# A change to a kernel

A Trainium2 kernel in raw Bass. Each change is traced through the code before it is run; then its result is given, and at the end why.

## The inputs

From the reference program:

~~~python
kernel_name = 'mk_decoder_preln_d4_seqx_r8_b6c9bd'
~~~

The reference program's inputs, by name, type and shape:

~~~text
x: float32 [16, 64, 256]
ctx_512: float32 [16, 64, 64]
L0_attn_Wq: float32 [192, 256]
L0_attn_Wk: float32 [192, 256]
L0_attn_Wv: float32 [384, 256]
L0_attn_Wb: float32 [6, 256]
L0_attn_Wa: float32 [6, 256]
L0_attn_A_log: float32 [6]
L0_attn_dt_bias: float32 [6]
L0_attn_conv_wq: float32 [192, 4]
L0_attn_conv_wk: float32 [192, 4]
L0_attn_conv_wv: float32 [384, 4]
L0_attn_Wg: float32 [384, 256]
L0_attn_norm_w: float32 [64]
L0_attn_Wo: float32 [256, 384]
L0_ffn_gate_w: float32 [256, 8]
L0_ffn_fc1_w: float32 [8, 256, 256]
L0_ffn_fc1_b: float32 [8, 256]
L0_ffn_fc2_w: float32 [8, 256, 256]
L0_ffn_fc2_b: float32 [8, 256]
L0_ffn_alpha: float32 [8]
L1_attn_Wa: float32 [64, 256]
L1_attn_ba: float32 [64]
L1_attn_Wb: float32 [64, 256]
L1_attn_bb: float32 [64]
L1_attn_Wout: float32 [256, 64]
L1_attn_bout: float32 [256]
L1_xattn_Wq: float32 [2048, 256]
L1_xattn_w_kc_q: float32 [16, 128, 192]
L1_xattn_w_kc_kv: float32 [16, 128, 64]
L1_xattn_W_qr: float32 [16, 192, 64]
L1_xattn_W_kr: float32 [16, 64, 64]
L1_xattn_Wo: float32 [256, 2048]
L1_ffn_Wg: float32 [8, 256, 256]
L1_ffn_Wu: float32 [8, 256, 256]
L1_ffn_Wd: float32 [8, 256, 256]
L1_ffn_Ga: float32 [2, 256, 64]
L1_ffn_Gb: float32 [2, 64, 256]
L1_ffn_Ua: float32 [2, 256, 64]
L1_ffn_Ub: float32 [2, 64, 256]
L1_ffn_Da: float32 [2, 256, 64]
L1_ffn_Db: float32 [2, 64, 256]
L1_ffn_Wr: float32 [256, 8]
L1_ffn_temperature: float32 [1]
L2_attn_Wq: float32 [16, 256, 16]
L2_attn_bq: float32 [16, 16]
L2_attn_Wk: float32 [16, 256, 16]
L2_attn_bk: float32 [16, 16]
L2_attn_Wv: float32 [16, 256, 16]
L2_attn_bv: float32 [16, 16]
L2_attn_Wo: float32 [256, 256]
L2_attn_bo: float32 [256]
L2_xattn_Wq: float32 [2048, 256]
L2_xattn_w_kc_q: float32 [16, 128, 192]
L2_xattn_w_kc_kv: float32 [16, 128, 64]
L2_xattn_W_qr: float32 [16, 192, 64]
L2_xattn_W_kr: float32 [16, 64, 64]
L2_xattn_Wo: float32 [256, 2048]
L2_ffn_weight: float32 [256, 256]
L2_ffn_scale: float32 [256]
L2_ffn_expert_masks: float32 [32, 256, 256]
L2_ffn_router_w: float32 [32, 256]
L3_attn_Wq_a: float32 [256, 192]
L3_attn_q_norm_w: float32 [192]
L3_attn_Wq_b: float32 [192, 3072]
L3_attn_Wk_rope: float32 [256, 64]
L3_attn_Wkv_a: float32 [256, 64]
L3_attn_kv_norm_w: float32 [64]
L3_attn_Wkv_b: float32 [64, 4096]
L3_attn_Wo: float32 [2048, 256]
L3_ffn_A: float32 [8, 64, 256]
L3_ffn_Bw: float32 [8, 256, 64]
L3_ffn_Wg: float32 [8, 256]
~~~

## The kernel

This version passes the check below. Parts that the changes do not touch are left out, as marked.

~~~python
from contextlib import ExitStack, contextmanager
import concourse.bass as bass
from concourse import mybir
P = 128
BATCH, SEQ, D = 16, 64, 256
TOK = BATCH * SEQ
NT = TOK // P
KC = D // P
BANK = 512
EPS_LN = 1e-5
ALU = mybir.AluOpType
ACT = mybir.ActivationFunctionType
AX = mybir.AxisListType
F32 = mybir.dt.float32
BF16 = mybir.dt.bfloat16
# ... lines 16 to 23 stand in the diff
    def take(self, *dims, rows=P, dt=F32):
        n = 1
        for d in dims:
            n *= d
        words = (n + 1) // 2 if dt == BF16 else n
        assert self.at + words <= self.cols, (self.at, words, self.cols)
        ap = self.tensor[0:rows, self.at:self.at + words]
        self.at += words
# ... lines 32 to 38 left out
    def clear(self):
        self.at = 0
class Named:
    pass
class Kit:
    @contextmanager
    def stage(self, *names):
        nc = self.nc
        self.serial += 1
        named = {n: nc.alloc_semaphore(f"{n}_{self.serial}") for n in names}
        if self.former:
            nc.clear_and_free_semaphores(self.former)
        self.former = list(named.values())
        with nc.Block() as block:
            yield block, named
class Chain:
    def __init__(self, eng, sem):
        self.eng, self.sem, self.n = eng, sem, 0
    def step(self, ins):
        self.n += 1
        ins.then_inc(self.sem, 1)
        self.eng.wait_ge(self.sem, self.n)
    def add(self, ins):
        self.n += 1
        ins.then_inc(self.sem, 1)
    def settle(self):
        self.eng.wait_ge(self.sem, self.n)
def bc(ap, dim, n):
    lst = [list(p) for p in ap.ap]
    lst.insert(dim, [0, n])
    return bass.AP(tensor=ap.tensor, offset=ap.offset, ap=lst)
# ... lines 70 to 74 left out
        def _(sp):
            sp.dma_start(k.x, k.dram["x"].rearrange("b t d -> (b t) d").rearrange("(j p) d -> p j d", p=P)).then_inc(s["x_in"], 16)
            sp.dma_start(causal, k.dram["const_causal"]).then_inc(s["causal_in"], 16)
            sp.dma_start(k.rev, k.dram["const_rev"]).then_inc(s["x_in"], 16)
            sp.wait_ge(s["x_in"], 32)
        @block.vector
        def _(dve):
            nc.vector.memset(k.eps, EPS_LN).then_inc(s["halves"], 1)
            dve.wait_ge(s["causal_in"], 16)
            nc.vector.tensor_copy(k.causal, causal).then_inc(s["halves"], 1)
            dve.wait_ge(s["ident"], 1)
            nc.vector.tensor_copy(k.ident16, k.ident).then_inc(s["halves"], 1)
        @block.gpsimd
        def _(pool):
            nc.gpsimd.memset(k.ident, 0.0).then_inc(s["zeroed"], 1)
            pool.wait_ge(s["zeroed"], 1)
            nc.gpsimd.affine_select(out=k.ident, in_=k.ident, compare_op=ALU.not_equal, fill=1.0, base=0,
                                    pattern=[[-1, P]], channel_multiplier=1).then_inc(s["ident"], 1)
def layernorm(k, eps=EPS_LN):
    nc, x, h, hT, ps = k.nc, k.x, k.h, k.hT, k.ps
    stats, mv, std, rstd = k.nstats, k.nmv, k.nstd, k.nrstd
    with k.stage("stats", "aggr", "veps", "std", "rstd", "normed", "turned", "hT") as (block, s):
# ... lines 97 to 112 left out
        def _(pe):
            for j in range(NT):
                pe.wait_ge(s["normed"], j + 1)
                for c in range(KC):
                    at = (j % 4) * P
                    last = nc.tensor.transpose(ps[:, (j // 4) * KC + c, at:at + P], h[:, j, c * P:(c + 1) * P], k.ident)
                last.then_inc(s["turned"], 1)
        @block.scalar
        def _(act):
            act.wait_ge(s["veps"], 1)
            nc.scalar.activation(std, std, ACT.Sqrt).then_inc(s["std"], 1)
            for half in range(2):
                act.wait_ge(s["turned"], 4 * half + 4)
                for c in range(KC):
                    nc.scalar.copy(hT[:, c, half * BANK:(half + 1) * BANK], ps[:, half * KC + c, :]).then_inc(s["hT"], 1)
NORM_SEMS = ("n_stats", "n_aggr", "n_std", "n_rstd", "n_shift", "n_normed", "n_turned", "n_hT")
def norm_front(k, s, dve, i):
    nc = k.nc
    for j in (2 * i, 2 * i + 1):
        nc.vector.bn_stats(k.nstats[:, j, :], k.x[:, j, :]).then_inc(s["n_stats"], 1)
    for j in (2 * i, 2 * i + 1):
        dve.wait_ge(s["n_stats"], j + 1)
        nc.vector.bn_aggr(k.nmv[:, j, :], k.nstats[:, j, :]).then_inc(s["n_aggr"], 1)
def norm_back(k, s, dve, i):
    nc = k.nc
    pair = slice(2 * i, 2 * i + 2)
    dve.wait_ge(s["n_std"], i + 1)
    nc.vector.reciprocal(k.nrstd[:, pair], k.nstd[:, pair]).then_inc(s["n_rstd"], 1)
    dve.wait_ge(s["n_rstd"], i + 1)
    nc.vector.scalar_tensor_tensor(k.nshift[:, pair], k.nmv[:, pair, 0], -1.0, k.nrstd[:, pair], ALU.mult, ALU.mult).then_inc(s["n_shift"], 1)
def norm_root(k, s, act, i):
    nc = k.nc
    act.wait_ge(s["n_aggr"], 2 * i + 2)
    nc.scalar.activation(k.nstd[:, 2 * i:2 * i + 2], k.nmv[:, 2 * i:2 * i + 2, 1], ACT.Sqrt, bias=k.eps).then_inc(s["n_std"], 1)
def norm_scale(k, s, act, i):
    nc = k.nc
    act.wait_ge(s["n_shift"], i + 1)
    for j in (2 * i, 2 * i + 1):
        nc.scalar.activation(k.h[:, j, :], k.x[:, j, :], ACT.Identity, bias=k.nshift[:, j:j + 1],
                             scale=k.nrstd[:, j:j + 1]).then_inc(s["n_normed"], 1)
def norm_turn(k, s, pe, i, banks):
# ... lines 154 to 156 left out
    for jj in range(2):
        pe.wait_ge(s["n_normed"], 2 * i + jj + 1)
# ... lines 159 to 162 left out
def norm_copy(k, s, act, i, banks):
    nc = k.nc
    act.wait_ge(s["n_turned"], i + 1)
    nc.scalar.copy(k.hT[:, :, 2 * i * P:(2 * i + 2) * P],
                   k.ps[:, banks[i % 2], :].rearrange("p (c t) -> p c t", c=KC)).then_inc(s["n_hT"], 1)
def norm_scalar_part(k, s, act, banks):
    for i in range(NT // 2):
        norm_root(k, s, act, i)
        if i:
            norm_scale(k, s, act, i - 1)
        if i >= 2:
            norm_copy(k, s, act, i - 2, banks)
    norm_scale(k, s, act, NT // 2 - 1)
    norm_copy(k, s, act, NT // 2 - 2, banks)
    norm_copy(k, s, act, NT // 2 - 1, banks)
def load_L1_attn(k, w, sem):
    d, eng = k.dram, k.nc.sync
    w.wab = w.region.take(KC, P)
    w.wout = w.region.take(D, rows=64)
    w.bias = w.region.take(2, rows=64)
    w.bout = w.region.take(D)
    eng.dma_start(w.wab, d["L1_attn_WabT"].rearrange("(c p) s -> p c s", p=P)).then_inc(sem, 16)
    eng.dma_start(w.wout, d["L1_attn_WoutT"]).then_inc(sem, 16)
    eng.dma_start(w.bias, d["L1_attn_bab"]).then_inc(sem, 16)
    eng.dma_start(w.bout, row_on_all(d["L1_attn_bout"])).then_inc(sem, 16)
# ... lines 188 to 250 stand in the diff
    w.krep = w.region.take(2, 2, NT, SEQ)
    w.vt = w.region.take(BATCH, GQA_KV * GQA_D)
    w.gmask = w.region.take(2 * GQA_G)
    n, cols = 4, NT * SEQ
    for row in range(4):
        src = d["ctxK"][row]
        eng.dma_start(w.krep[32 * row:32 * row + 32, :, :, :, :].rearrange("p c i j t -> p (c i) (j t)"),
                      bass.AP(tensor=src.tensor, offset=src.offset, ap=[[0, GQA_G], [n * cols, GQA_D], [cols, n], [1, cols]])).then_inc(sem, 16)
    for half in range(2):
# ... lines 260 to 262 left out
def stage_gqa(k, w):
    nc, ps, x = k.nc, k.ps, k.x
# ... lines 265 to 279 left out
    with k.stage("hzero", "hd", "spread", "vzero", "vones", "vals", "scored", "maxed", "centred", "expd", "turned", "copied",
# ... lines 281 to 345 left out
        def _(act):
            def queries(u):
# ... lines 348 to 350 left out
                for b in range(2):
                    ins = nc.scalar.copy(hd[64 * b:64 * b + 64, u % 3, :, b * SEQ:(b + 1) * SEQ],
# ... lines 353 to 384 left out
        def _(dve):
# ... lines 386 to 394 left out
            def finish(u):
# ... lines 396 to 406 left out
                xv = x[:, j, :].rearrange("p (c f) -> p c f", c=2)[:, :, 64 * ip:64 * ip + 64]
# ... lines 408 to 425 left out
NH, DH = 16, 64
class Latent:
    def __init__(self, room, more, kk, kvt, pm, turned_room):
        self.kk = kk
        self.kvt = kvt
        self.pm = pm
# ... lines 432 to 440 left out
def attend(k, block, s, t, key_rows, q_of, q_hooks, scale, causal=None, turn_banks=(2, 3)):
    nc, ps, x = k.nc, k.ps, k.x
    @block.tensor
    def _(pe):
        def scores(h):
# ... lines 446 to 452 left out
            for b in range(BATCH):
                tok, at = b * SEQ, (b // 2) * SEQ
                last = nc.tensor.matmul(ps[64 * (b % 2):64 * (b % 2) + 64, 4 + hh, at:at + SEQ],
                                        q_of(h)[:, tok:tok + SEQ], t.kk[r0:r1, tok:tok + SEQ],
                                        start=causal is None, stop=True, skip_group_check=causal is not None,
                                        tile_position=(r0, 64 * (b % 2)))
# ... lines 459 to 468 left out
        def weigh(u):
# ... lines 470 to 472 left out
            for n in range(8):
                jp, b = divmod(n, 2)
# ... lines 475 to 504 left out
    def _(act):
        def copy_context(u, hh):
            act.wait_ge(s["pv"], u + 1)
            for jj in range(2):
                dst = t.ctxT[64 * hh:64 * hh + 64, u, :].rearrange("p (a j b q) -> p a j b q", j=2, b=2, q=SEQ)[:, :, jj]
                src = ps[64 * jj:64 * jj + 64, 6:8, :].rearrange("p c (a b e q) -> p (c a) b e q", a=2, b=2, e=2)[:, :, :, hh]
                nc.scalar.copy(dst, src).then_inc(s["ctx"], 1)
        for h in range(NH + 7):
# ... lines 513 to 519 left out
            if 4 <= h < NH + 4:
# ... lines 521 to 524 left out
                nc.scalar.copy(t.pT[:, (g // 2) % 2, g % 2, :, :].rearrange("p a b -> p (a b)"), ps[:, turn_banks[g % 2], :]).then_inc(s["copied"], 1)
# ... lines 526 to 536 left out
    def _(dve):
# ... lines 538 to 567 left out
        for i in range(NT // 2):
            dve.wait_ge(s["out"], i + 1)
            xv = x[:, 2 * i:2 * i + 2, :].rearrange("p a b -> p (a b)")
            nc.vector.tensor_tensor(xv, xv, ps[:, (0, 1, 4, 5)[i], :], ALU.add).then_inc(s["added"], 1)
            dve.wait_ge(s["added"], i + 1)
            norm_front(k, s, dve, i)
            norm_back(k, s, dve, i)
# ... lines 575 to 581 stand in the diff
    w.kckv = r.take(NH, DH)
    w.wo = r.take(NH, D)
    w.raw = r.take(8, DH)
    w.rope = r.take(2, DH)
    eng.dma_start(w.wq, d[L + "Wq"].rearrange("(h p) d -> p h d", p=P)).then_inc(sem, 16)
    n = 16
    if L == "L1_xattn_":
        w.kcqT = r.take(NH, 2, P, rows=96)
        eng.dma_start(w.kcqT, d[L + "kcqT"].rearrange("h (a q) p -> q h a p", a=2)).then_inc(sem, 16)
    else:
        w.kcq = r.take(NH, 192)
        eng.dma_start(w.table, d["const_rope192"]).then_inc(sem, 16)
        n = 32
        eng.dma_start(w.kcq, d[L + "w_kc_q"].rearrange("h p q -> p h q")).then_inc(sem, 16)
    for hh in range(2):
        rows = slice(64 * hh, 64 * hh + 64)
        eng.dma_start(w.qr[rows, :, :], d[L + "qrT"].rearrange("(a e) r q -> e r a q", e=2)[hh]).then_inc(sem, 16)
        eng.dma_start(w.kr[rows, :, :], d[L + "krT"].rearrange("(a e) r q -> e r a q", e=2)[hh]).then_inc(sem, 16)
        for jp in range(4):
            b0 = 4 * jp + 2 * hh
            eng.dma_start(w.raw[rows, 2 * jp:2 * jp + 2, :], d["ctx_512"][b0:b0 + 2].rearrange("b t d -> t b d")).then_inc(sem, 16)
    eng.dma_start(w.kckv, d[L + "w_kc_kv"].rearrange("h p q -> p h q")).then_inc(sem, 16)
# ... lines 604 to 616 stand in the diff
            def first_products(g):
                if g >= 2:
                    pe.wait_ge(s["c1s"], g - 1)
                for a in range(2):
                    for i in range(4):
                        h = 4 * g + i
                        r = slice(64 * (h % 2), 64 * (h % 2) + 64)
# ... lines 624 to 626 left out
                last.then_inc(s["c1"], 1)
            def output_products(g):
                if g:
                    pe.wait_ge(s["pms"], g)
                for i in range(4):
                    h = 4 * g + i
                    last = nc.tensor.matmul(ps[64 * (h % 2):64 * (h % 2) + 64, 2, (i // 2) * D:(i // 2 + 1) * D],
                                            w.kckv[:, h, :], w.wo[:, h, :], start=True, stop=True,
                                            tile_position=(0, 64 * (h % 2)))
                last.then_inc(s["pm"], 1)
# ... lines 637 to 675 stand in the diff
                last = nc.tensor.transpose(ps[:, 6 + n // 4, (n % 4) * P:(n % 4 + 1) * P],
                                           kvd[:, n, :, :].rearrange("p a d -> p (a d)"), k.ident)
            last.then_inc(s["kkT"], 1)
# ... lines 679 to 688 stand in the diff
                act.wait_ge(s["c1"], g + 1)
                cv = c1[:, :, 4 * g:4 * g + 4, :].rearrange("p a (i e) d -> p e a i d", e=2)
                for e in range(2):
                    ins = nc.scalar.copy(cv[:, e], ps[0:96, 5 * (g % 2) + e, 0:256].rearrange("p (a i d) -> p a i d", a=2, i=2))
# ... lines 693 to 702 stand in the diff
            cos, sin = bc(w.rope[:, 0, :], 1, 8), w.rope[:, 1, :]
            for e in range(2):
                o, i = slice(32 * e, 32 * e + 32), slice(32 - 32 * e, 64 - 32 * e)
                nc.vector.tensor_tensor(tmp[:, :, o], w.raw[:, :, i], bc(sin[:, o], 1, 8), ALU.mult).then_inc(s["rope"], 1)
            dve.wait_ge(s["rope"], 2)
            nc.vector.tensor_tensor(w.raw, w.raw, cos, ALU.mult).then_inc(s["rope"], 1)
            dve.wait_ge(s["rope"], 3)
            nc.vector.tensor_tensor(w.raw, w.raw, tmp, ALU.add).then_inc(s["rope"], 1)
            dve.wait_ge(s["rope"], 4)
            nc.vector.tensor_copy(kvd, bc(w.raw, 2, 2)).then_inc(s["dup"], 1)
            dve.wait_ge(s["vzero"], 1)
# ... lines 714 to 747 stand in the diff
    with k.stage(*CORE_SEMS) as (block, s):
        def pe_q(pe, h):
            u, half = divmod(h, 2)
            if u >= 1:
                pe.wait_ge(s["q_ready"], 2 * u - 1 + half)
            for c in range(KC):
                last = nc.tensor.matmul(ps[:, half, :], nf[:, c, 2 * u:2 * u + 2, :].rearrange("p h d -> p (h d)"),
                                        k.hT[:, c, half * BANK:(half + 1) * BANK], start=c == 0, stop=c == KC - 1)
            last.then_inc(s["q_proj"], 1)
        def act_q(act, h):
# ... lines 758 to 761 left out
            nc.scalar.copy(qb[:, u % 2, half * BANK:(half + 1) * BANK], ps[:, half, :]).then_inc(s["q_ready"], 1)
# ... lines 763 to 767 left out
def stage_L2_xattn(k, w):
    nc, ps = k.nc, k.ps
    k.work.clear()
    qf = k.work.take(KC, NH, 192)
    pm = k.work.take(NH // 2, D)
    kk = k.work.take(TOK)
    kvt = k.work.take(8, 2, DH)
# ... lines 775 to 781 stand in the diff
    ro = w.region.take(2, 2, BANK, rows=96)
    sn = k.h.rearrange("p j d -> p (j d)")[0:96, 0:2 * BANK].rearrange("p (a t) -> p a t", a=2)
    swapped = ps[0:96, 0:2, :].rearrange("p a (b t) -> p a b t", t=SEQ)
    swapped = bass.AP(tensor=swapped.tensor, offset=swapped.offset + BANK,
                      ap=[list(swapped.ap[0]), [-BANK, 2]] + [list(e) for e in swapped.ap[2:]])
    with k.stage("cosed", "sined", "roped", *CORE_SEMS) as (block, s):
# ... lines 788 to 809 left out
        def dve_q(dve, v):
# ... lines 811 to 814 left out
            nc.vector.tensor_tensor(rv, ps[0:96, 0:2, :].rearrange("p a (b t) -> p a b t", t=SEQ),
                                    bc(w.table[:, 0, :, :], 2, 8), ALU.mult).then_inc(s["cosed"], 1)
            if v:
                dve.wait_ge(s["roped"], v)
            nc.vector.tensor_tensor(sn.rearrange("p a (b t) -> p a b t", t=SEQ), swapped,
                                    bc(w.table[:, 1, :, :], 2, 8), ALU.mult).then_inc(s["sined"], 1)
        def copy_q(act, v):
# ... lines 822 to 826 left out
            nc.scalar.copy(qb[r, (h // 2) % 2, half * BANK:(half + 1) * BANK], ps[r, 2, :]).then_inc(s["q_ready"], 1)
# ... lines 828 to 831 left out
        def _(pool):
            for v in range(2 * NH):
                pool.wait_ge(s["cosed"], v + 1)
                pool.wait_ge(s["sined"], v + 1)
                nc.gpsimd.tensor_tensor(ro[:, v % 2, :, :], ro[:, v % 2, :, :], sn, ALU.add).then_inc(s["roped"], 1)
# ... lines 837 to 847 left out
    w.mark = r.at
# ... lines 849 to 851 left out
    w.wo = r.take(NH, D)
    w.rope = k.fixed.take(2, DH)
# ... lines 854 to 869 left out
def stage_L3_attn(k, w):
    nc, ps = k.nc, k.ps
    k.work.clear()
    EPS = 1e-6
    pm = k.work.take(NH // 2, D)
    kk = k.work.take(TOK)
    kvt = k.work.take(8, 2, DH)
# ... lines 877 to 884 left out
    kr = qb[:, 2, :].rearrange("p (a d) -> p a d", d=DH)
    with k.stage("lat", "sq", "mean", "std", "rstd", "qn", "km", "kvn", "kra", "krb") as (block, s):
        @block.tensor
        def _(pe):
            pe.wait_ge(w.sem, w.loaded)
            for j in range(NT):
                for c in range(KC):
                    last = nc.tensor.matmul(ps[:, j, 0:384], k.hT[:, c, j * P:(j + 1) * P], w.all[:, c, :],
                                            start=c == 0, stop=c == KC - 1)
                last.then_inc(s["lat"], 1)
# ... lines 895 to 925 left out
    with k.stage("vzero", "t_qn", "t_km", "c_qn", "c_km", "c_lat", "t_kv", "nope", "noped", "pm", "pms", "kvs") as (block, s):
# ... lines 927 to 958 left out
        def _(pool):
            nc.gpsimd.memset(kvt, 0.0).then_inc(s["vzero"], 1)
        @block.scalar
        def _(act):
            for g in range(4):
                act.wait_ge(s["pm"], g + 1)
                nc.scalar.copy(pm[:, 2 * g:2 * g + 2, :].rearrange("p a d -> p (a d)"), ps[:, 7, :]).then_inc(s["pms"], 1)
        @block.vector
        def _(dve):
            for g in range(2):
                dve.wait_ge(s["t_qn"], g + 1)
                for a in range(2):
                    ins = nc.vector.tensor_scalar(qnT[:, a, g * BANK:(g + 1) * BANK], ps[0:96, 2 * g + a, :], w.qw[:, a:a + 1], None,
# ... lines 972 to 975 left out
                for jp in range(2):
                    ins = nc.vector.tensor_copy(
# ... lines 978 to 989 left out
    w.region.at = w.mark
# ... lines 991 to 1024 left out
        def _(pool):
            for v in range(2 * NH):
                q = qb[hi, (v // 2) % 3, (v % 2) * BANK:(v % 2 + 1) * BANK]
                pool.wait_ge(s["q_top"], v + 1)
                pool.wait_ge(s["cosed"], v + 1)
                pool.wait_ge(s["sined"], 2 * v + 2)
                nc.gpsimd.tensor_tensor(q, q, sn[hi, v % 2, :], ALU.add).then_inc(s["q_ready"], 1)
# ... lines 1032 to 1038 left out
def pick_first(k, chain, vals, f, sel, picked=None):
# ... lines 1040 to 1078 left out
    nc, ps, x, E = k.nc, k.ps, k.x, 8
# ... lines 1080 to 1142 left out
        def _(pool):
            for q in range(2 * E):
                pool.wait_ge(s["w_top"], q + 1)
                nc.gpsimd.tensor_tensor(w_rest[:, q % 2], half_weights(q), w_top[:, q % 2], ALU.subtract).then_inc(s["w_rest"], 1)
# ... lines 1147 to 1223 left out
    nc, ps, x, E = k.nc, k.ps, k.x, 8
# ... lines 1225 to 1279 left out
        def _(pool):
            for q in range(2 * E):
                pool.wait_ge(s["w_top"], 2 * q + 2)
                for i, t in enumerate(half_weights(q)):
                    nc.gpsimd.tensor_tensor(w_rest[:, q % 2, i], t, w_top[:, q % 2, i], ALU.subtract).then_inc(s["w_rest"], 1)
# ... lines 1285 to 1385 left out
BLOCKS = (TOK - 32) // P + 32
def stage_L2_ffn(k, w):
    nc, ps, x, h, E = k.nc, k.ps, k.x, k.h, 32
    MAGIC = 1.5 * 2 ** 23
    GROUP, LOADS, STORES, TURNED, WEIGHTS = 3, 4, 3, 3, 4
# ... lines 1391 to 1397 left out
    before, every = r.take(P, dt=BF16), r.take(P, dt=BF16)
# ... lines 1399 to 1403 left out
    table = r.take(BLOCKS, dt=I32)
# ... lines 1405 to 1413 left out
        loaded = lambda g: (s[f"slots{g % LOADS}"], 16 * (g // LOADS + 1))
# ... lines 1415 to 1539 left out
            nc.vector.tensor_scalar(table[row], passed[row], E - 1.0, float(KC * D), ALU.min, ALU.mult).then_inc(s["table"], 1)
# ... lines 1541 to 1567 left out
    nc, ps, x, E, R = k.nc, k.ps, k.x, 8, 64
# ... lines 1569 to 1604 left out
        def _(act):
            act.wait_ge(s["shifted"], 1)
            nc.scalar.activation(pr, pr, ACT.Exp).then_inc(s["exps"], 1)
            for j in range(NT):
                act.wait_ge(s["turned"], j + 1)
                if j >= 2:
                    act.wait_ge(s["y"], j - 1)
                nc.scalar.copy(lowT[:, j % 2, :], ps[:, 2 + j % 2, :]).then_inc(s["copied"], 1)
# ... lines 1613 to 1633 left out
    w.bias = r.take(3, KC)
# ... lines 1635 to 1638 left out
    eng.dma_start(w.bias, d[p + "bias"]).then_inc(sem, 16)
# ... lines 1640 to 1643 left out
    nc, ps, x = k.nc, k.ps, k.x
# ... lines 1645 to 1654 left out
        def _(pe):
            pe.wait_ge(w.sem, w.loaded)
            for i, t in enumerate((w.q, w.k)):
                for m in range(2):
                    for half in range(2):
                        for c in range(KC):
                            last = nc.tensor.matmul(ps[:, 4 * i + 2 * m + half, :], t[:, c, m * P:(m + 1) * P],
                                                    k.hT[:, c, half * BANK:(half + 1) * BANK], start=c == 0, stop=c == KC - 1)
                    last.then_inc(s["qk"], 1)
        @block.gpsimd
        def _(pool):
            pool.wait_ge(w.sem, w.loaded)
            nc.gpsimd.tensor_tensor(x, x, bc(w.bo, 1, NT), ALU.add).then_inc(s["xb"], 1)
        @block.vector
        def _(dve):
            dve.wait_ge(w.sem, w.loaded)
            for g in range(2):
                nc.vector.tensor_scalar(bk[:, g, :], w.bias[:, 1, :], w.pmask[:, g:g + 1], None, ALU.mult).then_inc(s["bk"], 1)
            for m in range(2):
                dve.wait_ge(s["qk"], m + 1)
                nc.vector.tensor_scalar(qT[:, m, :], ps[:, 2 * m:2 * m + 2, :].rearrange("p a b -> p (a b)"), w.bias[:, 0, m:m + 1], None,
                                        ALU.add).then_inc(s["copied"], 1)
        @block.scalar
        def _(act):
            act.wait_ge(w.sem, w.loaded)
            act.wait_ge(s["bk"], 2)
            for m in range(2):
                act.wait_ge(s["qk"], m + 3)
                for g in range(2):
                    nc.scalar.activation(kexp[:, m, g, :], ps[:, 4 + 2 * m:6 + 2 * m, :].rearrange("p a b -> p (a b)"), ACT.Identity,
                                         bias=bk[:, g, m:m + 1], scale=w.pmask[:, g:g + 1]).then_inc(s["copied"], 1)
# ... lines 1686 to 1689 left out
        def _(sp):
            sp.wait_ge(s["blank"], 1)
            sp.dma_start(k.sorted_in.rearrange("(b p) d -> p b d", p=P), bc(blank, 1, BLOCKS)).then_inc(s["cleared"], 16)
            sp.wait_ge(s["cleared"], 16)
# ... lines 1694 to 1757 left out
        def _(pool):
            nc.gpsimd.memset(vblk, 0.0).then_inc(s["vzero"], 1)
            nc.gpsimd.memset(blank, 0.0).then_inc(s["blank"], 1)
# ... lines 1761 to 1832 left out
    w.rows = r.take(2, NH0)
# ... lines 1834 to 1847 left out
    for half in range(2):
# ... lines 1849 to 1853 left out
def stage_L0_attn(k, w):
    nc, ps, x = k.nc, k.ps, k.x
# ... lines 1856 to 1861 left out
    mark = k.work.at, r.at
# ... lines 1863 to 1867 left out
    dst = lambda n: qk[:, n, :] if n < 4 else vf[:, n - 4, :]
# ... lines 1869 to 1922 left out
    with k.stage("z", "az", "e", "ln", "ea", "g", "sq", "ss", "lns", "rinv", "unit", "vT", "vc", "wn") as (block, s):
# ... lines 1924 to 1940 left out
        def _(pool):
            nc.gpsimd.tensor_tensor(gate.rearrange("p j (h d) -> p (j h) d", d=DV0), gate.rearrange("p j (h d) -> p (j h) d", d=DV0),
                                    bc(w.norm, 1, NT * NH0), ALU.mult).then_inc(s["wn"], 1)
        @block.scalar
        def _(act):
# ... lines 1946 to 1951 left out
            for n in (0, 2):
                for m in (n, n + 1):
# ... lines 1954 to 1956 left out
                    nc.scalar.activation(rinv[:, m % 2, :], ps[0:96, 2 * (m % 2):2 * (m % 2) + 2, :].rearrange("p a b -> p (a b)"), ACT.Ln,
                                         bias=1e-6).then_inc(s["lns"], 1)
# ... lines 1959 to 1988 left out
    k.work.at, r.at = mark
    ot = k.hT.rearrange("p c t -> p (c t)")
    o_tm = k.work.take(NT, 384)
    spare = Region(k.h.rearrange("p j d -> p (j d)"), NT * D)
# ... lines 1993 to 2008 left out
    with k.stage(*names) as (block, s):
# ... lines 2010 to 2018 left out
        def _(pe):
# ... lines 2020 to 2027 left out
            def products(h, q, bank):
                n, rows = h // 3, slice(32 * (h % 3), 32 * (h % 3) + 32)
                for j in range(NT):
                    for half, own in enumerate(halves):
                        last = nc.tensor.matmul(ps[own, bank, j * SEQ:(j + 1) * SEQ], qk[rows, 2 + n, tokens(j, half)],
                                                qk[rows, q + n, tokens(j, half)], start=True, stop=True,
                                                tile_position=(32 * (h % 3), SEQ * half))
# ... lines 2035 to 2077 left out
            def solve(h):
                pe.wait_ge(s["R"], nth(h, 5, 5))
                for j in range(NT):
                    for half, own in enumerate(halves):
                        last = nc.tensor.matmul(ps[own, 3 * (h % 2), j * DV0:(j + 1) * DV0], Rm[h % 4][own, j, :],
                                                vt[own, j, h * DV0:(h + 1) * DV0], start=True, stop=True,
                                                tile_position=(SEQ * half, SEQ * half))
# ... lines 2085 to 2253 left out
    r.at = mark[1]
    k.work.at = mark[0] + NT * 384
# ... lines 2256 to 2258 left out
    with k.stage("sq", "ss", "eps", "std", "rstd", "on", "og", "turned", "copied", "y", "added",
# ... lines 2260 to 2310 left out
        def _(pe):
# ... lines 2312 to 2324 left out
                    for c in range(3):
                        last = nc.tensor.matmul(ps[:, 4 + i % 4, 0:D], oT[:, i, c, :], w.o[:, c, :], start=c == 0, stop=c == 2)
                    last.then_inc(s["y"], 1)
            for i in range(NT // 2):
                norm_turn(k, s, pe, i, (0, 1))
def no_load(k, w, sem):
# ... lines 2331 to 2350 stand in the diff
        k.x = fixed.take(NT, D)
        k.h = fixed.take(NT, D)
        k.hT = fixed.take(KC, TOK)
        k.ident = fixed.take(P)
        k.ident16 = fixed.take(P, dt=BF16)
        k.rev = fixed.take(32)
        k.causal = fixed.take(NT * SEQ, dt=BF16)
        k.nstats, k.nmv = fixed.take(NT, 6), fixed.take(NT, 2)
        k.nstd, k.nrstd, k.nshift, k.eps = fixed.take(NT), fixed.take(NT), fixed.take(NT), fixed.take(1)
        k.sorted_in, k.sorted_out = (nc.dram_tensor(n, (BLOCKS * P, D), F32).ap() for n in ("sorted_in", "sorted_out"))
        stored = nc.alloc_semaphore("stored")
        constants(k)
        loads = {}
# ... lines 2364 to 2370 stand in the diff
        start_loads(0)
        for n, layer in enumerate(STAGES):
            start_loads(n + 1)
            rounded = ROUNDED_COLS.get(layer, 0)
            with ExitStack() as room:
                k.work = Region(room.enter_context(nc.sbuf_tensor(f"work_{n}", [P, work_cols - rounded], F32)), work_cols - rounded)
# ... lines 2377 to 2383 left out
            def _(sp):
                sp.dma_start(out.rearrange("b t d -> (b t) d").rearrange("(j p) d -> p j d", p=P), k.x).then_inc(stored, 16)
                sp.wait_ge(stored, 16)
def lay_out(inputs):
# ... lines 2388 to 2393 left out
    def rope(dim, repeat):
# ... lines 2395 to 2445 left out
    for L in ("L1_xattn_", "L2_xattn_"):
# ... lines 2447 to 2479 left out
~~~

## The check

Each version is built for the chip and then run in the instruction-level simulator with its race detector on. The run must end, and the outputs must be finite and agree with the reference within bounds. A version can fail by a data race, a semaphore race, a deadlock, NaN or inf, wrong values, a read of memory that it has not written, or a refusal by the build. The simulator fills memory that was never written with NaN and refuses most reads of bytes that still belong to an earlier tile.

## Change 1, to the kernel above

~~~diff
--- before.py
+++ after.py
@@ -16,8 +16,8 @@
 F32R = mybir.dt.float32r
 U32 = mybir.dt.uint32
 I32 = mybir.dt.int32
-W_COLS = 16384
-STAGES = list(range(12))
+W_COLS = (16256, 16776)
+STAGES = list(range(11))
 class Region:
     def __init__(self, tensor, cols):
         self.tensor, self.cols, self.at = tensor, cols, 0
@@ -188,63 +188,6 @@
     return 64
 def row_on_all(ap, n=P):
     return bass.AP(tensor=ap.tensor, offset=ap.offset, ap=[[0, n]] + [list(p) for p in ap.ap])
-def stage_L1_attn(k, w):
-    nc, ps = k.nc, k.ps
-    k.work.clear()
-    a = k.work.take(TOK, rows=64)
-    b = k.work.take(TOK, rows=64)
-    hs = k.work.take(TOK, rows=64)
-    S = 64
-    with k.stage("proj", "tanh", "cut", "scan", "out", "hb", "xh", "xs", *NORM_SEMS) as (block, s):
-        @block.tensor
-        def _(pe):
-            pe.wait_ge(w.sem, w.loaded)
-            for g in range(2):
-                for half in range(2):
-                    for c in range(KC):
-                        last = nc.tensor.matmul(ps[0:S, 2 * g + half, :], w.wab[:, c, g * S:(g + 1) * S],
-                                                k.hT[:, c, half * BANK:(half + 1) * BANK], start=c == 0, stop=c == KC - 1)
-                last.then_inc(s["proj"], 1)
-            pe.wait_ge(s["scan"], 1)
-            for j in range(NT):
-                last = nc.tensor.matmul(ps[:, 4 + j // 2, (j % 2) * D:(j % 2 + 1) * D], hs[:, j * P:(j + 1) * P],
-                                        w.wout, start=True, stop=True)
-                if j % 2:
-                    last.then_inc(s["out"], 1)
-            for i in range(NT // 2):
-                norm_turn(k, s, pe, i, (0, 1))
-        @block.scalar
-        def _(act):
-            act.wait_ge(w.sem, w.loaded)
-            for g, dst in enumerate((a, b)):
-                act.wait_ge(s["proj"], g + 1)
-                nc.scalar.activation(dst, ps[0:S, 2 * g:2 * g + 2, :].rearrange("p a b -> p (a b)"), ACT.Tanh,
-                                     bias=w.bias[:, g:g + 1]).then_inc(s["tanh"], 1)
-            norm_scalar_part(k, s, act, (0, 1))
-        @block.gpsimd
-        def _(pool):
-            pool.wait_ge(w.sem, w.loaded)
-            nc.gpsimd.tensor_tensor(k.h, k.h, bc(w.bout, 1, NT), ALU.add).then_inc(s["hb"], 1)
-            pool.wait_ge(s["hb"], 1)
-            nc.gpsimd.tensor_tensor(k.x, k.x, k.h, ALU.add).then_inc(s["xh"], 1)
-        @block.vector
-        def _(dve):
-            dve.wait_ge(s["tanh"], 1)
-            nc.vector.memset(a.rearrange("p (b t) -> p b t", t=SEQ)[:, :, 0:1], 0.0).then_inc(s["cut"], 1)
-            dve.wait_ge(s["cut"], 1)
-            dve.wait_ge(s["tanh"], 2)
-            nc.vector.tensor_tensor_scan(hs, a, b, 0.0, ALU.mult, ALU.add).then_inc(s["scan"], 1)
-            dve.wait_ge(s["xh"], 1)
-            for i in range(NT // 2):
-                dve.wait_ge(s["out"], i + 1)
-                nc.vector.tensor_tensor(k.x[:, 2 * i:2 * i + 2, :].rearrange("p a b -> p (a b)"),
-                                        k.x[:, 2 * i:2 * i + 2, :].rearrange("p a b -> p (a b)"), ps[:, 4 + i, :],
-                                        ALU.add).then_inc(s["xs"], 1)
-                dve.wait_ge(s["xs"], i + 1)
-                norm_front(k, s, dve, i)
-                if i:
-                    norm_back(k, s, dve, i - 1)
-            norm_back(k, s, dve, NT // 2 - 1)
 GQA_KV, GQA_G, GQA_D = 8, 4, 8
 def load_gqa(k, w, sem):
     d, eng = k.dram, k.nc.sync
@@ -575,7 +518,8 @@
 def load_latent_cross(k, w, sem, L):
     d, eng = k.dram, k.nc.sync
     r = w.region
-    w.table = r.take(2, 2, SEQ, rows=96)
+    if L == "L2_xattn_":
+        w.table = r.take(2, 2, SEQ, rows=96)
     w.wq = r.take(NH, D)
     w.qr = r.take(NH // 2, 192)
     w.kr = r.take(NH // 2, DH)
@@ -604,13 +548,12 @@
     eng.dma_start(w.wo, d[L + "WoT"].rearrange("(h p) d -> p h d", p=P)).then_inc(sem, 16)
     eng.dma_start(w.rope, d["const_rope64"]).then_inc(sem, 16)
     return 16 * (1 + 12 + 3) + n
-def fold_cross(k, w, t, c1, nf, qf):
+def fold_cross(k, w, t, c1, qf):
     nc, ps = k.nc, k.ps
     spare = Region(k.h.rearrange("p j d -> p (j d)"), NT * D)
     kvd = spare.take(8, 2, DH)
     tmp = spare.take(8, DH)
-    c2 = spare.take(4, DH)
-    with k.stage("vzero", "vals", "c1", "c1s", "c2", "c2s", "nf", "nfs", "pm", "pms", "qf", "qfs", "rope", "dup", "kkT", "kks") as (block, s):
+    with k.stage("vzero", "vals", "c1", "c1s", "pm", "pms", "qf", "qfs", "rope", "dup", "kkT", "kks") as (block, s):
         @block.tensor
         def _(pe):
             pe.wait_ge(w.sem, w.loaded)
@@ -637,39 +580,17 @@
             first_products(0)
             output_products(0)
             for g in range(4):
-                if nf is not None:
-                    if g < 3:
-                        first_products(g + 1)
-                    pe.wait_ge(s["c1s"], g + 1)
-                    if g:
-                        pe.wait_ge(s["c2s"], g)
-                    for i in range(4):
-                        for a in range(2):
-                            last = nc.tensor.matmul(ps[:, 3, i * DH:(i + 1) * DH], w.kcqT[:, 4 * g + i, a, :],
-                                                    c1[:, a, 4 * g + i, :], start=a == 0, stop=a == 1)
-                    last.then_inc(s["c2"], 1)
-                    if g < 3:
-                        output_products(g + 1)
-                    pe.wait_ge(s["c2s"], g + 1)
-                    if g:
-                        pe.wait_ge(s["nfs"], g)
-                    for i in range(4):
-                        for c in range(KC):
-                            last = nc.tensor.matmul(ps[:, 4, (c * 4 + i) * DH:(c * 4 + i + 1) * DH],
-                                                    w.wq[:, 4 * g + i, c * P:(c + 1) * P], c2[:, i, :], start=True, stop=True)
-                    last.then_inc(s["nf"], 1)
-                else:
-                    for i in range(4):
-                        h = 4 * g + i
-                        if h >= 2:
-                            pe.wait_ge(s["qfs"], h - 1)
-                        for c in range(KC):
-                            last = nc.tensor.matmul(ps[:, 3 + h % 2, c * 192:(c + 1) * 192],
-                                                    w.wq[:, h, c * P:(c + 1) * P], w.kcq[:, h, :], start=True, stop=True)
-                        last.then_inc(s["qf"], 1)
-                    if g < 3:
-                        first_products(g + 1)
-                        output_products(g + 1)
+                for i in range(4):
+                    h = 4 * g + i
+                    if h >= 2:
+                        pe.wait_ge(s["qfs"], h - 1)
+                    for c in range(KC):
+                        last = nc.tensor.matmul(ps[:, 3 + h % 2, c * 192:(c + 1) * 192],
+                                                w.wq[:, h, c * P:(c + 1) * P], w.kcq[:, h, :], start=True, stop=True)
+                    last.then_inc(s["qf"], 1)
+                if g < 3:
+                    first_products(g + 1)
+                    output_products(g + 1)
             pe.wait_ge(s["c1s"], 4)
             pe.wait_ge(s["dup"], 1)
             for n in range(8):
@@ -679,10 +600,6 @@
         @block.gpsimd
         def _(pool):
             nc.gpsimd.memset(t.kvt, 0.0).then_inc(s["vzero"], 1)
-        def copy_folded(act, g):
-            act.wait_ge(s["nf"], g + 1)
-            nc.scalar.copy(nf[:, :, 4 * g:4 * g + 4, :].rearrange("p c h d -> p c (h d)"),
-                           ps[:, 4, :].rearrange("p (c f) -> p c f", c=2)).then_inc(s["nfs"], 1)
         @block.scalar
         def _(act):
             for g in range(4):
@@ -693,10 +610,6 @@
                 ins.then_inc(s["c1s"], 1)
                 act.wait_ge(s["pm"], g + 1)
                 nc.scalar.copy(t.pm[:, 2 * g:2 * g + 2, :].rearrange("p a d -> p (a d)"), ps[:, 2, :]).then_inc(s["pms"], 1)
-                if nf is not None and g:
-                    copy_folded(act, g - 1)
-            if nf is not None:
-                copy_folded(act, 3)
         @block.vector
         def _(dve):
             dve.wait_ge(w.sem, w.loaded)
@@ -714,34 +627,219 @@
             for jj in range(2):
                 rows = slice(64 * jj, 64 * jj + 64)
                 nc.vector.tensor_copy(t.kvt[rows, :, jj, :], w.raw[rows, :, :]).then_inc(s["vals"], 1)
-            if nf is not None:
-                for g in range(4):
-                    dve.wait_ge(s["c2"], g + 1)
-                    if g:
-                        dve.wait_ge(s["nf"], g)
-                    nc.vector.tensor_copy(c2, ps[:, 3, 0:256].rearrange("p (i d) -> p i d", d=DH)).then_inc(s["c2s"], 1)
-            else:
-                for h in range(NH):
-                    dve.wait_ge(s["qf"], h + 1)
-                    nc.vector.tensor_copy(qf[:, :, h, :], ps[:, 3 + h % 2, 0:384].rearrange("p (c q) -> p c q", c=2)).then_inc(s["qfs"], 1)
+            for h in range(NH):
+                dve.wait_ge(s["qf"], h + 1)
+                nc.vector.tensor_copy(qf[:, :, h, :], ps[:, 3 + h % 2, 0:384].rearrange("p (c q) -> p c q", c=2)).then_inc(s["qfs"], 1)
             dve.wait_ge(s["kkT"], 1)
             kkv = t.kk.rearrange("p (a j b t) -> p a b j t", a=4, j=2, b=2)
             for jp in range(4):
                 at = (jp % 2) * 256
                 nc.vector.tensor_copy(kkv[:, jp], ps[:, 6 + jp // 2, at:at + 256].rearrange("p (b j t) -> p b j t", b=2, j=2)).then_inc(s["kks"], 1)
-def stage_L1_xattn(k, w):
+def stage_L1_both(k, w):
     nc, ps = k.nc, k.ps
     k.work.clear()
     nf = k.work.take(KC, NH, DH)
     pm = k.work.take(NH // 2, D)
     kk = k.work.take(TOK)
     kvt = k.work.take(8, 2, DH)
-    mark = k.work.at
-    c1 = k.work.take(2, NH, DH, rows=96)
-    f = Named()
-    f.pm, f.kk, f.kvt = pm, kk, kvt
-    fold_cross(k, w, f, c1, nf, None)
-    k.work.at = mark
+    a = k.work.take(TOK, rows=64)
+    b = k.work.take(TOK, rows=64)
+    hs = k.work.take(TOK, rows=64)
+    c1 = k.work.take(2, 2, 4, DH, rows=96)
+    c2 = k.work.take(2, 4, DH)
+    tmp = k.work.take(8, DH)
+    S = 64
+    turned_in = (5, 6)
+    with k.stage("proj", "tanh", "cut", "scan", "out", "hb", "xh", "xs", "vzero", "vals", "c1", "c1s", "c2", "c2s", "nf", "nfs",
+                 "pm", "pms", "rope", "kkT", "kks", *NORM_SEMS) as (block, s):
+        @block.tensor
+        def _(pe):
+            def gates(g):
+                for half in range(2):
+                    for c in range(KC):
+                        last = nc.tensor.matmul(ps[0:S, 2 * g + half, :], w.wab[:, c, g * S:(g + 1) * S],
+                                                k.hT[:, c, half * BANK:(half + 1) * BANK], start=c == 0, stop=c == KC - 1)
+                last.then_inc(s["proj"], 1)
+            def turned_keys():
+                pe.wait_ge(s["rope"], 4)
+                for n in range(8):
+                    for half in range(2):
+                        last = nc.tensor.matmul(ps[64 * half:64 * half + 64, 6 + n // 4, (n % 4) * P:(n % 4 + 1) * P],
+                                                w.raw[:, n, :], k.ident, start=True, stop=True, tile_position=(0, 64 * half))
+                last.then_inc(s["kkT"], 1)
+            def first_products(g):
+                if g:
+                    pe.wait_ge(s["c1s"], g)
+                for half in range(2):
+                    for i in range(4):
+                        h = 4 * g + i
+                        r = slice(64 * (h % 2), 64 * (h % 2) + 64)
+                        at = (2 * half + i // 2) * DH
+                        last = nc.tensor.matmul(ps[0:96, h % 2, at:at + DH], w.qr[r, h // 2, half * 96:(half + 1) * 96],
+                                                w.kr[r, h // 2, :], start=True, stop=True, tile_position=(64 * (h % 2), 0))
+                last.then_inc(s["c1"], 1)
+            def second_products(g):
+                pe.wait_ge(s["c1s"], g + 1)
+                if g:
+                    pe.wait_ge(s["c2s"], g)
+                for i in range(4):
+                    for half in range(2):
+                        last = nc.tensor.matmul(ps[:, 3, i * DH:(i + 1) * DH], w.kcqT[:, 4 * g + i, half, :], c1[:, g % 2, half, i, :],
+                                                start=half == 0, stop=half == 1)
+                last.then_inc(s["c2"], 1)
+            def query_products(g):
+                pe.wait_ge(s["c2s"], g + 1)
+                if g >= 2:
+                    pe.wait_ge(s["nfs"], g - 1)
+                for i in range(4):
+                    for c in range(KC):
+                        at = (c * 4 + i) * DH
+                        last = nc.tensor.matmul(ps[:, (4, 7)[g % 2], at:at + DH], w.wq[:, 4 * g + i, c * P:(c + 1) * P],
+                                                c2[:, g % 2, i, :], start=True, stop=True)
+                last.then_inc(s["nf"], 1)
+            def output_products(g):
+                if g:
+                    pe.wait_ge(s["pms"], g)
+                for i in range(4):
+                    h = 4 * g + i
+                    last = nc.tensor.matmul(ps[64 * (h % 2):64 * (h % 2) + 64, 2, (i // 2) * D:(i // 2 + 1) * D],
+                                            w.kckv[:, h, :], w.wo[:, h, :], start=True, stop=True,
+                                            tile_position=(0, 64 * (h % 2)))
+                last.then_inc(s["pm"], 1)
+            pe.wait_ge(w.sem, w.loaded)
+            gates(0)
+            gates(1)
+            turned_keys()
+            pe.wait_ge(s["tanh"], 1)
+            first_products(0)
+            pe.wait_ge(s["scan"], 1)
+            for j in range(NT):
+                if j == 4:
+                    pe.wait_ge(s["kks"], 4)
+                last = nc.tensor.matmul(ps[:, 4 + j // 2, (j % 2) * D:(j % 2 + 1) * D], hs[:, j * P:(j + 1) * P],
+                                        w.wout, start=True, stop=True)
+                if j % 2:
+                    last.then_inc(s["out"], 1)
+            output_products(0)
+            second_products(0)
+            first_products(1)
+            pe.wait_ge(s["xs"], 2)
+            norm_turn(k, s, pe, 0, turned_in)
+            query_products(0)
+            pe.wait_ge(s["xs"], 3)
+            norm_turn(k, s, pe, 1, turned_in)
+            output_products(1)
+            second_products(1)
+            first_products(2)
+            norm_turn(k, s, pe, 2, turned_in)
+            pe.wait_ge(s["xs"], 4)
+            query_products(1)
+            norm_turn(k, s, pe, 3, turned_in)
+            output_products(2)
+            second_products(2)
+            first_products(3)
+            query_products(2)
+            output_products(3)
+            second_products(3)
+            query_products(3)
+        @block.scalar
+        def _(act):
+            def copy_first(g):
+                act.wait_ge(s["c1"], g + 1)
+                if g >= 2:
+                    act.wait_ge(s["c2"], g - 1)
+                cv = c1[:, g % 2, :, :, :].rearrange("p a (i e) d -> p e a i d", e=2)
+                for e in range(2):
+                    ins = nc.scalar.copy(cv[:, e], ps[0:96, e, 0:256].rearrange("p (a i d) -> p a i d", a=2, i=2))
+                ins.then_inc(s["c1s"], 1)
+            def copy_output(g):
+                act.wait_ge(s["pm"], g + 1)
+                nc.scalar.copy(pm[:, 2 * g:2 * g + 2, :].rearrange("p a d -> p (a d)"), ps[:, 2, :]).then_inc(s["pms"], 1)
+            def copy_queries(g):
+                act.wait_ge(s["nf"], g + 1)
+                nc.scalar.copy(nf[:, :, 4 * g:4 * g + 4, :].rearrange("p c h d -> p c (h d)"),
+                               ps[:, (4, 7)[g % 2], :].rearrange("p (c f) -> p c f", c=2)).then_inc(s["nfs"], 1)
+            act.wait_ge(w.sem, w.loaded)
+            for g, dst in enumerate((a, b)):
+                act.wait_ge(s["proj"], g + 1)
+                nc.scalar.activation(dst, ps[0:S, 2 * g:2 * g + 2, :].rearrange("p a b -> p (a b)"), ACT.Tanh,
+                                     bias=w.bias[:, g:g + 1]).then_inc(s["tanh"], 1)
+            copy_first(0)
+            norm_root(k, s, act, 0)
+            copy_output(0)
+            norm_root(k, s, act, 1)
+            norm_scale(k, s, act, 0)
+            copy_first(1)
+            norm_copy(k, s, act, 0, turned_in)
+            norm_root(k, s, act, 2)
+            norm_scale(k, s, act, 1)
+            copy_queries(0)
+            norm_copy(k, s, act, 1, turned_in)
+            copy_output(1)
+            norm_root(k, s, act, 3)
+            norm_scale(k, s, act, 2)
+            copy_first(2)
+            norm_copy(k, s, act, 2, turned_in)
+            copy_queries(1)
+            norm_scale(k, s, act, 3)
+            norm_copy(k, s, act, 3, turned_in)
+            copy_output(2)
+            copy_first(3)
+            copy_queries(2)
+            copy_output(3)
+            copy_queries(3)
+        @block.gpsimd
+        def _(pool):
+            nc.gpsimd.memset(kvt, 0.0).then_inc(s["vzero"], 1)
+            pool.wait_ge(w.sem, w.loaded)
+            nc.gpsimd.tensor_tensor(k.h, k.h, bc(w.bout, 1, NT), ALU.add).then_inc(s["hb"], 1)
+            pool.wait_ge(s["hb"], 1)
+            nc.gpsimd.tensor_tensor(k.x, k.x, k.h, ALU.add).then_inc(s["xh"], 1)
+        @block.vector
+        def _(dve):
+            def copy_second(g):
+                dve.wait_ge(s["c2"], g + 1)
+                if g >= 2:
+                    dve.wait_ge(s["nf"], g - 1)
+                nc.vector.tensor_copy(c2[:, g % 2, :, :], ps[:, 3, 0:256].rearrange("p (i d) -> p i d", d=DH)).then_inc(s["c2s"], 1)
+            dve.wait_ge(w.sem, w.loaded)
+            cos, sin = bc(w.rope[:, 0, :], 1, 8), w.rope[:, 1, :]
+            for e in range(2):
+                o, i = slice(32 * e, 32 * e + 32), slice(32 - 32 * e, 64 - 32 * e)
+                nc.vector.tensor_tensor(tmp[:, :, o], w.raw[:, :, i], bc(sin[:, o], 1, 8), ALU.mult).then_inc(s["rope"], 1)
+            dve.wait_ge(s["rope"], 2)
+            nc.vector.tensor_tensor(w.raw, w.raw, cos, ALU.mult).then_inc(s["rope"], 1)
+            dve.wait_ge(s["rope"], 3)
+            nc.vector.tensor_tensor(w.raw, w.raw, tmp, ALU.add).then_inc(s["rope"], 1)
+            dve.wait_ge(s["rope"], 4)
+            dve.wait_ge(s["vzero"], 1)
+            for jj in range(2):
+                rows = slice(64 * jj, 64 * jj + 64)
+                nc.vector.tensor_copy(kvt[rows, :, jj, :], w.raw[rows, :, :]).then_inc(s["vals"], 1)
+            dve.wait_ge(s["tanh"], 1)
+            nc.vector.memset(a.rearrange("p (b t) -> p b t", t=SEQ)[:, :, 0:1], 0.0).then_inc(s["cut"], 1)
+            dve.wait_ge(s["cut"], 1)
+            dve.wait_ge(s["tanh"], 2)
+            nc.vector.tensor_tensor_scan(hs, a, b, 0.0, ALU.mult, ALU.add).then_inc(s["scan"], 1)
+            dve.wait_ge(s["kkT"], 1)
+            kkv = kk.rearrange("p (a j b t) -> p a b j t", a=4, j=2, b=2)
+            for jp in range(4):
+                at = (jp % 2) * 256
+                nc.vector.tensor_copy(kkv[:, jp], ps[:, 6 + jp // 2, at:at + 256].rearrange("p (b j t) -> p b j t", b=2, j=2)).then_inc(s["kks"], 1)
+            dve.wait_ge(s["xh"], 1)
+            for i in range(NT // 2):
+                dve.wait_ge(s["out"], i + 1)
+                xv = k.x[:, 2 * i:2 * i + 2, :].rearrange("p a b -> p (a b)")
+                nc.vector.tensor_tensor(xv, xv, ps[:, 4 + i, :], ALU.add).then_inc(s["xs"], 1)
+                dve.wait_ge(s["xs"], i + 1)
+                norm_front(k, s, dve, i)
+                if i:
+                    norm_back(k, s, dve, i - 1)
+                if i in (1, 3):
+                    copy_second(i // 2)
+            norm_back(k, s, dve, NT // 2 - 1)
+            copy_second(2)
+            copy_second(3)
     w.region.clear()
     t = Latent(w.region, w.region, kk, kvt, pm, w.region)
     qb = w.region.take(2, TOK)
@@ -775,7 +873,7 @@
     c1 = k.work.take(2, NH, DH, rows=96)
     f = Named()
     f.pm, f.kk, f.kvt = pm, kk, kvt
-    fold_cross(k, w, f, c1, None, qf)
+    fold_cross(k, w, f, c1, qf)
     w.region.at = 2 * 2 * SEQ
     t = Latent(w.region, w.region, kk, kvt, pm, w.region)
     qb = w.region.take(2, TOK)
@@ -2331,20 +2429,19 @@
     return 0
 SUBLAYERS = [
     (load_L0_attn, stage_L0_attn), (load_gqa, stage_gqa), (load_L0_ffn, stage_L0_ffn),
-    (load_L1_attn, stage_L1_attn),
-    (lambda k, w, sem: load_latent_cross(k, w, sem, "L1_xattn_"), stage_L1_xattn), (load_L1_ffn, stage_L1_ffn),
+    (lambda k, w, sem: load_L1_attn(k, w, sem) + load_latent_cross(k, w, sem, "L1_xattn_"), stage_L1_both), (load_L1_ffn, stage_L1_ffn),
     (load_L2_attn, stage_L2_attn), (lambda k, w, sem: load_latent_cross(k, w, sem, "L2_xattn_"), stage_L2_xattn), (load_L2_ffn, stage_L2_ffn),
     (load_L3_attn, stage_L3_attn), (load_gqa, stage_gqa), (load_L3_ffn, stage_L3_ffn),
 ]
-ROUNDED_COLS = {2: 5120, 5: 6144}
+ROUNDED_COLS = {2: 5120, 4: 6144}
 def decoder(nc, dram, out):
     with ExitStack() as ctx:
         k = Kit()
         k.nc, k.dram, k.serial, k.former = nc, dram, 0, []
-        total, fixed_cols = 53200, 7904
+        total, fixed_cols = 53200, 7872
         arena = ctx.enter_context(nc.sbuf_tensor("fixed", [P, fixed_cols], F32))
-        wreg = [ctx.enter_context(nc.sbuf_tensor(f"weights{i}", [P, W_COLS], F32)) for i in range(2)]
-        work_cols = total - fixed_cols - 2 * W_COLS
+        wreg = [ctx.enter_context(nc.sbuf_tensor(f"weights{i}", [P, W_COLS[i]], F32)) for i in range(2)]
+        work_cols = total - fixed_cols - sum(W_COLS)
         k.ps = ctx.enter_context(nc.psum_tensor("ps", [P, 8, BANK], F32))
         fixed = Region(arena, fixed_cols)
         k.fixed = fixed
@@ -2364,7 +2461,7 @@
         def start_loads(n):
             if n < len(STAGES):
                 w = Named()
-                w.region = Region(wreg[n % 2], W_COLS)
+                w.region = Region(wreg[n % 2], W_COLS[n % 2])
                 w.sem = nc.alloc_semaphore(f"weights_of_{STAGES[n]}")
                 w.loaded = SUBLAYERS[STAGES[n]][0](k, w, w.sem)
                 loads[n] = w
~~~

### Trace

**Step 1. Hunks.**
- Header: `W_COLS = (16256, 16776)`, eleven stages.
- `stage_L1_attn` removed. Its scan work moves to `stage_L1_both`.
- `load_latent_cross`: `w.table` is taken only for L2.
- `fold_cross`: `nf` branch, `c2`, `copy_folded` and four semaphores removed.
- `stage_L1_both`: one block over all eight PSUM banks. New `a`, `b`, `hs`, double-slot `c1` and `c2`, `tmp` in `k.work`, and hand-ordered PE, ACT and DVE streams.
- L2 call: `fold_cross(k, w, f, c1, qf)`.
- `SUBLAYERS` merged, `ROUNDED_COLS` key 5 becomes 4, `fixed_cols` 7872, per-parity region sizes.

**Step 2. Space.** The merged load is stage 3, so it uses region 1. `load_L1_attn` takes 256+256+2+256 = 770 columns. The cross load takes wq 4096, qr 1536, kr 512, kckv 1024, wo 4096, raw 512, rope 128, kcqT 4096 = 16000. The sum 16770 is 67080 bytes, against 16776 columns, or 67104 bytes. It fits by 24 bytes. L2's cross is stage 6, region 0: 256+16000-4096+3072 = 15232 of 16256.

Work columns are 53200-7872-16256-16776 = 12296. L2's fold takes qf 6144, pm 2048, kk 1024, kvt 1024, c1 2048 = 12288, which leaves 32 bytes. `stage_L1_both` takes 2048+2048+1024+1024+3072+1024+512+512 = 11264. The overall total, 53200 columns or 212800 bytes, is unchanged.

The printed fixed takes are 6144+128+64+32+256+64+25 = 6713, plus 128 for L3's rope. Takes of several other stages are left out and cannot be summed.

**Step 3. Load counts and names.** `load_L1_attn` returns 64 for four DMAs. The cross load issues wq, kcqT, twelve in the `hh` loop and three more: 17, and returns 256+16 = 272. The lambda's sum 336 is 21 increments of 16, all on `w.sem`, and every consumer waits for the whole. `w.bias`, `w.bout`, `w.wab` and `w.wout` collide with no cross name. L2 keeps the table first, so `w.region.at = 2 * 2 * SEQ` still protects 256 columns. `SUBLAYERS` now has 3+2+3+3 = 11 entries, and index 4 is L1's FFN, matching `ROUNDED_COLS`.

**Step 4. What is left of `fold_cross`.** Do any waits outlive their producers? The removed `c2`, `nf`, `c2s`, `nfs` appear in no remaining line there. The `qf` loop is the old `else` body, with `qfs` produced by DVE. `c2` is no longer taken from `spare` or used. It closes.

**Step 5. Key duplication by matmul.** The old route copied raw twice into `kvd` and transposed. The new one multiplies `w.raw[:, n, :]` [128,64] as stationary by `k.ident`, giving raw transposed [64,128], at partitions 0 and 64 with column positions 0 and 64. The result is both duplicated halves, the same layout `kkv` reads. PE waits `rope` 4: DVE increments twice in the loop, then two more. So raw is final. K is 128 for both halves, so one row tile writes banks 6 and 7. The Trainium skill's PSUM page warns only about different row tiles sharing a bank. `first_products` does use rows 0 and 64, but puts them in banks `h % 2`, so that warning is met too.

**Step 6. Banks 0 to 3.** Gates write 0,1 then 2,3. `first_products(0)` overwrites 0,1 after `tanh` 1, whose activation is their only reader. Banks 2 and 3 are rewritten after PE's `scan` wait. DVE waited `tanh` 2 before the scan, so their reader is done. Later trips: `output_products(g)` waits `pms` g, `second_products(g)` waits `c2s` g, `first_products(g)` waits `c1s` g. For g=3 each waits 3, the count its previous evacuation gives.

**Step 7. Banks 4 to 7.** The `hs` products write 4 and 5, then `kks` 4 gates j=4, so 6 and 7 have been emptied of keys. DVE's add i reads bank 4+i and increments `xs`.
- Turn 0 writes bank 5 after `xs` 2; query 0 writes bank 4, covered by the same wait.
- Turn 1 writes bank 6 after `xs` 3.
- Query 1 writes bank 7 after `xs` 4.
- Query 2 returns to bank 4 after `nfs` 1; query 3 to bank 7 after `nfs` 2.

Turns 2 and 3 reuse 5 and 6. The reuse wait of `norm_turn` lies in left-out lines. In ACT order `norm_copy(0)` and `norm_copy(1)` do precede the scales that turns 2 and 3 need: `norm_scale(2)` comes after `norm_copy(1)`, so `n_normed` 5 is issued after both copies.

**Step 8. SBUF slots.** Is `c1` slot 0 overwritten while being read? `copy_first(2)` waits `c2` 1, and trip 3 waits `c2` 2: the products that read those slots. `copy_second(2)` and `(3)` wait `nf` 1 and 2 likewise. `c2s` and `c1s` then order the readers after the writers. The index `at = (2 * half + i // 2) * DH` matches `p (a i d)`, and bank `e` is `i % 2`, matching `(i e)`. Query destinations `(c * 4 + i) * DH` match the `(c f)` copy.

**Step 9. `k.h`, `k.x`, `k.hT`, `kvt`.** Old fold scratch lived in `k.h`; now `tmp` is in work, so pool's bias add on `k.h` has no overlap. `norm_scale` overwrites `k.h` after `n_shift`, which follows DVE's `xh` wait. `norm_copy` overwrites `k.hT` after ACT's own `proj` 2 wait, when the gates have read it. `kvt` copies wait `vzero`. The in-place rope updates wait `rope` 2, then 3. DVE's two-input operands all start at partition 0; pool touches SBUF only.

**Step 10. Can the hand order lock?** DVE i=1 issues `copy_second(0)`, needing `c2` 1. PE reaches it after all `out` increments, with `c1s` 1 from ACT's `copy_first(0)`, issued before any norm work. ACT's `copy_output(0)` needs only `pm` 1. `norm_root(1)` needs DVE's front 1, and `norm_back(0)` needs `n_std` 1, already issued.

Middle: `copy_queries(0)` needs query 0, which needs turn 0 (`norm_scale(0)` done) and `c2s` 1. `norm_copy(1)` needs `xs` 3, and the add of DVE i=2 needs only `out` 3. DVE i=3 issues `norm_back(2)`, with `norm_root(2)` done, then `copy_second(1)`, which needs `c1s` 2 from `copy_first(1)`, done. `copy_first(2)` precedes turn 2's copy, and PE issues first 2 before turn 2.

Last: `copy_queries(1)` needs `c2s` 2. Then `norm_back(3)`, turn 3, output 2, `c1s` 3, `c2s` 3, query 2, output 3, `c1s` 4, query 3. Every wait points backwards, so no cycle exists.

**Step 11. After the block.** `w.region.clear()` reuses weights once the block has ended; the next load goes to the other region. Only nf, pm, kk and kvt are carried on, all taken first in work. The printed lines up to `CORE_SEMS` take nothing more from `k.work`. The new stage names hold no duplicate, and 29 semaphores are modest against the 256 on the core, of which some are reserved.

**Step 12. Weighing.** No printed line yields a fault. The riskiest new access is query 1 on bank 7 among the residual adds, closed by `pe.wait_ge(s["xs"], 4)`. What remains open is unseen takes against the slightly smaller region 0, work and fixed areas; the tight sums of step 2 suggest sizes fitted on purpose. The forecast is a pass.

Verdict before the run: it passes the check (chance of passing: 85 in 100).

### Result

The version passed the check. It also gave the right result on a Trainium2 chip.

## Why change 1 passed

A near version failed with a data race:

~~~text
PsumBankConflict: PSUM bank conflict (core 0): Activation READ(ps) and the earlier PE WRITE(ps) both use PSUM bank 0, partitions 0-31, and nothing orders them: the earlier instruction is PE instruction #2719 and engine Activation is only synchronized with PE instructions through #2712.
Prior Instruction I-5171 :  PE Matmult out=[dt.float32@ps_set+448:[[4096, 96], [1, 64]]] in=[dt.float32@weights1_set+6594:[[16776, 64], [1, 64]], dt.float32@weights1_set+5538:[[16776, 64], [1, 96]]] start_tensor_calc=True stop_tensor_calc=True tile_size=(64, 128) tile_position=(0, 0) 
[cut]
~~~

From that version to this one (the hunks that bear on the fault; 6 others are left out):

~~~diff
--- before.py
+++ after.py
@@ -669,11 +669,11 @@
                 last.then_inc(s["kkT"], 1)
             def first_products(g):
-                if g >= 2:
-                    pe.wait_ge(s["c1s"], g - 1)
+                if g:
+                    pe.wait_ge(s["c1s"], g)
                 for half in range(2):
                     for i in range(4):
                         h = 4 * g + i
                         r = slice(64 * (h % 2), 64 * (h % 2) + 64)
-                        at = 256 * (g % 2) + (2 * half + i // 2) * DH
+                        at = (2 * half + i // 2) * DH
                         last = nc.tensor.matmul(ps[0:96, h % 2, at:at + DH], w.qr[r, h // 2, half * 96:(half + 1) * 96],
                                                 w.kr[r, h // 2, :], start=True, stop=True, tile_position=(64 * (h % 2), 0))
@@ -714,5 +713,4 @@
             pe.wait_ge(s["tanh"], 1)
             first_products(0)
-            first_products(1)
             pe.wait_ge(s["scan"], 1)
             for j in range(NT):
@@ -749,7 +750,6 @@
                     act.wait_ge(s["c2"], g - 1)
                 cv = c1[:, g % 2, :, :, :].rearrange("p a (i e) d -> p e a i d", e=2)
-                at = 256 * (g % 2)
                 for e in range(2):
-                    ins = nc.scalar.copy(cv[:, e], ps[0:96, e, at:at + 256].rearrange("p (a i d) -> p a i d", a=2, i=2))
+                    ins = nc.scalar.copy(cv[:, e], ps[0:96, e, 0:256].rearrange("p (a i d) -> p a i d", a=2, i=2))
                 ins.then_inc(s["c1s"], 1)
             def copy_output(g):
~~~

The place where the near version broke is banks 0 and 1, which PE fills with `first_products` and ACT empties with `copy_first`. Here group g begins with `pe.wait_ge(s["c1s"], g)` for every g above 0, and the increment rides on the second of ACT's two copies. ACT's queue is strict FIFO, so both banks are emptied before PE writes either again.

The near version waited only from g = 2, for g - 1, and gave odd groups columns 256 to 511. `first_products(1)` thus followed `first_products(0)` with no wait. Its write at `ps_set+448` is 256 + 192: g = 1, `half` = 1, i = 2, bank 0. In issue order that is the seventh matmul of its group, so #2719 puts the last one of group 0 at #2712, which is exactly how far Activation was synchronized. The reader is therefore likely the bank 0 copy of `copy_first(0)`, reading columns 0 to 255.

The deciding rule comes from the skill's PSUM page and agrees with the message: PE and ACT may not touch one bank and 32-partition quadrant unordered, and disjoint columns do not help. The wait for `c1s` g in every group above 0 removes the pair; both groups then start at column 0. The chip result was right.

The trace in hindsight. The forecast was right. Step 6 decided it: for banks 0 and 1 it names `first_products(g)` waits `c1s` g, the wait the near version lacked. Step 12 ranked bank 7 under `xs` 4 as riskiest instead.

Step 7 leaned on the left-out part of `norm_turn`, but closed turns 2 and 3 by ACT's order. Step 2 left unseen takes open; the build accepted the version, so the space doubt is settled.

To carry over. When matmul groups are double-buffered in halves of one PSUM bank, check that PE waits for the other engine's read of that bank, not merely for its own half to be free: disjoint columns do not separate engines.
